# A change to a kernel

A Trainium2 kernel in raw Bass. Each change is traced through the code before it is run; then its result is given, and at the end why.

## The inputs

From the reference program:

~~~python
kernel_name = 'mk_conv_seq_d2_conv_nchw64_r2_2a6a9c'
~~~

The reference program's inputs, by name, type and shape:

~~~text
x: float32 [8, 32, 128, 128]
L0_conv_conv_w: float32 [72, 32]
L0_conv_bn_gamma: float32 [72]
L0_conv_bn_beta: float32 [72]
L0_conv_bn_mean: float32 [72]
L0_conv_bn_var: float32 [72]
L0_conv_lamb_l: float32 [32]
L0_conv_lamb_h: float32 [32]
L0_conv_inside_all: float32 [32, 1, 1]
L1_conv_w1: float32 [32, 32, 20, 20]
~~~

## The kernel

This version passes the check below. Parts that the changes do not touch are left out, as marked.

~~~python
from contextlib import ExitStack
import numpy as np
import concourse.bass as bass
from concourse import mybir
N, C, H = 8, 32, 128
MODES = 20
GROUPS, TAPS = 8, 9
J, Q, S = 4, 3, 2
SQ = S * Q
IDX = SQ + 2
FN = 32
YC = 2 * FN
KT = TAPS + 1
KROWS = GROUPS * TAPS + 2
KPAD = 80
PLANE = SQ * MODES
NB1 = MODES + 1
WIDE = SQ * NB1
ND, NA, NB = 2 * WIDE, 3 * SQ * 8, 4 * WIDE
NTAB = ND + NA + NB
NTERM = 9
HALF = 33
NW = 2 * HALF
NF = MODES + 1
TRIPLES = 12
BPAD = 32
REACH = 4
LOWER = 12
O_LT = 0
O_RU = 2 * YC
O_BAS = O_RU + 4 * FN
O_BT = O_BAS + 3 * WIDE
O_TW = O_BT + N * N
O_LH = O_TW + NW
O_TURN = O_LH + 3 * H
NC128 = O_TURN + S * Q * C
P_A, P_B = 0, C
P_ONE = 2 * C
P_GAMMA, P_BETA, P_MEAN, P_VAR = (P_ONE + 1 + i for i in range(4))
NPAR = P_VAR + 1
def frequency(s, j, q):
    a = min(Q * j + q, MODES // 2)
    return a if s == 0 else (MODES - a) % MODES
def column(s, b):
    return b if s == 0 else (MODES - b) % MODES
def gaussian():
    k = np.exp(-0.5 * np.arange(-REACH, REACH + 1, dtype=np.float32) ** 2)
    return (k / k.sum()).astype(np.float64)
def channel_order():
    return np.arange(C).reshape(2, C // 4, 2).transpose(0, 2, 1).reshape(-1)
def blur_matrix(n):
    k = gaussian()
    m = np.zeros((n, n))
    for o in range(n):
        for i in range(2 * REACH + 1):
            m[o, min(max(o + i - REACH, 0), n - 1)] += k[i]
    return m
def constants():
    th = 2 * np.pi / H
# ... lines 60 to 64 left out
    basis = np.zeros((3, S, Q, NB1))
# ... lines 66 to 115 left out
    taps = np.concatenate([d.reshape(KT, J, ND), f.reshape(KT, J, NA), e.reshape(KT, J, NB)], 2)
    kept = np.concatenate([np.arange(HALF), np.arange(H - HALF, H)])
    tw = np.zeros((2, 2, BPAD, H))
    for b in range(MODES):
        tw[0, 0, b], tw[0, 1, b] = np.cos(th * h * b), -np.sin(th * h * (b + 1))
        tw[1, 0, b], tw[1, 1, b] = -np.sin(th * h * b), -np.cos(th * h * (b + 1))
    rows = blur_matrix(H)
    tw = (tw.reshape(128, H) @ rows.T)[:, kept] * (0.5 / (H * H))
    tw[:, HALF] = 0
    lh = np.zeros((3, 128, H))
    for s in range(3):
        for a in range(MODES + 1):
            lh[s, s * NF + a] = rows @ np.cos(th * h * a)
            lh[s, 64 + s * NF + a] = rows @ np.sin(th * h * a)
    wide = np.zeros((128, NC128), np.float32)
    order = np.arange(C).reshape(C // 2, 2).T.reshape(-1)
    lt = lt.reshape(H // 2, 2, YC).reshape(H // 2, -1)
    wide[:, O_LT:O_RU] = np.concatenate([lt, lt])
    wide[:, O_RU:O_BAS] = ru.reshape(H, -1)
    wide[:, O_BAS:O_BT] = basis.reshape(1, -1)
    wide[:, O_BT:O_TW] = blur_matrix(N).T.reshape(1, -1)
    wide[:, O_TW:O_LH] = tw
    wide[:, O_LH:O_TURN] = lh.reshape(3, 128, H // 2, 2).transpose(1, 0, 3, 2).reshape(128, -1)
    for s in range(S):
        for q in range(Q):
            at = O_TURN + (s * Q + (q if s == 0 else Q - 1 - q)) * C
            wide[q * C:(q + 1) * C, at:at + C] = blur_matrix(C).T[:, order]
    table = np.zeros((KPAD, J * NTAB), np.float32)
    table[:KROWS] = taps.reshape(KT, -1)[[*range(TAPS)] * GROUPS + [TAPS, TAPS // 2]]
    return wide, table
def hartley_conv_kernel(nc, x, wide, taps_table, params, conv_wt, mix_w, out):
    fp32 = mybir.dt.float32
    ALU = mybir.AluOpType
    ACT = mybir.ActivationFunctionType
    AX = mybir.AxisListType
    UNITS = 2
    HC = C // 2
    G1 = 8
    NG1 = C // G1
    def view(ap, *dims):
        return bass.AP(tensor=ap.tensor, offset=ap.offset, ap=[ap.ap[0], *[list(d) for d in dims]])
    def from_(n, least):
        return not isinstance(n, int) or n >= least
    ctx = ExitStack()
    with ctx:
        def sb(name, shape):
            return ctx.enter_context(nc.sbuf_tensor(name, shape, fp32))
        def sem(name):
            return ctx.enter_context(nc.semaphore(name))
        x_ring = sb("x_ring", [128, 2, C // 2, 2, H])
        k_wide = sb("k_wide", [128, NC128])
        table = sb("table", [KPAD, J * NTAB])
        par = sb("par", [KPAD, NPAR])
        conv_sb = sb("conv_sb", [C, GROUPS * TAPS])
        w_sb = sb("w_sb", [128, S * Q * MODES, C])
        y_sb = sb("y_sb", [128, 2, C, 2, FN])
        data = sb("data", [128, 2, IDX, 2, FN])
# ... lines 173 to 182 left out
        idle = sb("idle", [128, 256])
        mixin = sb("mixin", [128, Q * MODES, J, 3, N])
        mixed = sb("mixed", [Q * C, N, S * J, BPAD])
        modes = sb("modes", [128, 2, (C + 2) * NF + 1])
        cols = sb("cols", [128, 2, TRIPLES, NW])
        rows = sb("rows", [128, 2, C // 2, 2, H])
        ps = ctx.enter_context(nc.psum_tensor("ps", [128, 8, 512], fp32))
        consts_in, params_in, table_in, rest_in = map(
            sem, ("consts_in", "params_in", "table_in", "rest_in"))
        weights_in = sem("weights_in")
# ... lines 193 to 199 left out
        zeroed, mixin_dve, mixin_act, mix_done, mixed_act, mixed_dve = map(
            sem, ("zeroed", "mixin_dve", "mixin_act", "mix_done", "mixed_act", "mixed_dve"))
        gaps_zero, turned, modes_act, modes_dve, t_done, cols_act, cols_dve = map(
            sem, ("gaps_zero", "turned", "modes_act", "modes_dve", "t_done", "cols_act", "cols_dve"))
        f_done, rows_act, rows_dve = map(sem, ("f_done", "rows_act", "rows_dve"))
        out_done = [sem(f"out_done{i}") for i in range(2)]
        B_DATA, B_LF, B_COEF = 4, 5, 6
        B_T, B_F = 3, (5, 6, 7)
        B_TURN, B_MIX = 1, 5
        F_LINKS = 7
        WPART = S * Q * MODES // 8
        def const(offset, *dims):
            return view(k_wide[:, offset:offset + 1], *dims)
        block = ctx.enter_context(nc.Block())
        CHUNKS = [(s, r, 6 if s == 0 else 5) for s in range(3) for r in range(2)]
        PLACED = (1, 1, 2, 2, 3, 3)
        ROUND = 3
        @block.sync
        def _(sp):
            row_pairs = x.rearrange("n (k g) h w -> n k (g h w)", g=2).rearrange("n k (q e) -> n q k e", e=2 * H)
            def load(n, g):
                u = n % 2
                if n >= 2:
                    sp.wait_ge(s1_done, (n - 2) * NG1 + g + 1)
                cut = slice(g * G1 // 2, (g + 1) * G1 // 2)
                sp.dma_start(x_ring[:, u, cut, :, :].rearrange("q k r w -> q k (r w)"), row_pairs[n, :, cut, :]
                             ).then_inc(x_in[u * NG1 + g], 16)
            def load_table(j):
                sp.dma_start(table[:, j * NTAB:(j + 1) * NTAB], taps_table[:, j * NTAB:(j + 1) * NTAB]
                             ).then_inc(table_in, 16)
            def load_weights(piece):
                cut = slice(piece * WPART, (piece + 1) * WPART)
                sp.dma_start(w_sb[:, cut, :], mix_w[:, cut, :]).then_inc(weights_in, 16)
            sp.dma_start(k_wide[:, 0:O_BAS], wide[:, 0:O_BAS]).then_inc(consts_in, 16)
            for g in range(NG1):
                load(0, g)
            sp.dma_start(par[:, :], params).then_inc(params_in, 16)
            sp.dma_start(conv_sb[:, :], conv_wt).then_inc(params_in, 16)
            for g in range(NG1):
                load(1, g)
                load_table(g)
            sp.dma_start(k_wide[:, O_BAS:O_TW], wide[:, O_BAS:O_TW]).then_inc(basis_in, 16)
            for n in range(2, N):
                for g in range(NG1):
                    load(n, g)
                    if n in (3, 4):
                        load_weights((n - 3) * NG1 + g)
                if n == 5:
                    sp.dma_start(k_wide[:, O_TW:], wide[:, O_TW:]).then_inc(rest_in, 16)
            by_pair = out.rearrange("n (k g) h w -> n k (g h w)", g=2).rearrange("n k (q e) -> n q k e", e=2 * H)
            def store(n, u):
                for s in range(3):
                    sp.wait_ge(rows_act, n * ROUND + PLACED[2 * s])
                    sp.wait_ge(rows_dve, n * ROUND + PLACED[2 * s])
                    pairs = by_pair[bass.ds(n, 1), :, s:HC:3, :].rearrange("a q k e -> q (a k) e")
                    sp.dma_start(pairs, rows[:, u, s:HC:3, :, :].rearrange("q k r w -> q k (r w)")
                                 ).then_inc(out_done[u], 16)
            for n in range(2):
                store(n, n)
            with sp.Fori(1, N // 2) as it:
                for u in range(2):
                    store(it * 2 + u, u)
            for u in range(2):
                sp.wait_ge(out_done[u], 48 * (N // 2))
        @block.tensor
        def _(pe):
            def keep_busy(count):
                for _ in range(count):
                    nc.tensor.matmul(ps[:, 0, 0:256], idle[:, 0:128], idle[:, :], start=True, stop=True)
            def stage1(n, g):
# ... lines 270 to 274 left out
                for r in range(2):
                    for side in range(2):
                        for odd in range(2):
                            half = slice(odd * 64, odd * 64 + 64)
                            last = nc.tensor.matmul(
# ... lines 280 to 282 left out
                                start=(r == 0), stop=(r == 1))
                last.then_inc(s1_done, 1)
            def stage2(n):
                pe.wait_ge(y_ready, (n + 1) * UNITS)
                if n:
                    pe.wait_ge(data_out, n)
                for part in range(2):
                    for side in range(2):
                        for j in range(J):
                            last = nc.tensor.matmul(
# ... lines 293 to 295 left out
                                start=(side == 0), stop=(side == 1))
                last.then_inc(s2_done, 1)
            def filter_logits(n):
                if n == 0:
                    pe.wait_ge(params_in, 32)
                else:
                    pe.wait_ge(tanh_done, n)
                pe.wait_ge(data_out, n + 1)
                nc.tensor.matmul(ps[0:GROUPS * TAPS, B_LF, 0:1], conv_sb[:, :], data[0:C, n % 2, 0, 0, 0:1],
                                 start=True, stop=True).then_inc(lf_done, 1)
            def coefficients(n):
                if n == 0:
# ... lines 308 to 310 left out
                pe.wait_ge(kb_done, n + 1)
                for bank, lo, size in ((0, 0, ND + NA), (1, ND + NA, NB)):
                    for j in range(J):
                        at = j * NTAB + lo
                        last = nc.tensor.matmul(ps[32 * j:32 * j + 32, B_COEF + bank, 0:size],
                                                kb[0:KROWS, n % 2, :], table[0:KROWS, at:at + size],
                                                start=True, stop=True)
                last.then_inc(coef_done, 1)
            pe.wait_ge(idle_ready, 1)
            keep_busy(3)
# ... lines 321 to 343 left out
            for b in range(MODES):
# ... lines 345 to 351 left out
                if b % 8 == 7 or b == MODES - 1:
                    last.then_inc(mix_done, 1)
            def turn(n):
                if from_(n, 1):
                    pe.wait_ge(modes_act, n)
                    pe.wait_ge(modes_dve, n)
                for s in range(S):
                    for j in range(J):
                        here = [q for q in range(Q) if (Q * j + q <= MODES // 2 if s == 0
                                                        else 0 < Q * j + q < MODES // 2)]
                        a = Q * j + here[0] if s == 0 else MODES - (Q * j + here[-1])
                        first = here[0] if s == 0 else Q - 1 - here[-1]
                        size = len(here) * C
                        for quad in range(4):
                            to = a + quad % 2
                            bank, slot = (0, to) if to < LOWER else (1, to - LOWER)
                            last = nc.tensor.matmul(
                                ps[32 * quad:32 * quad + 32, B_TURN + bank, slot * C:slot * C + size],
                                mixed[:, n, s * J + j, :],
                                k_wide[0:Q * C, O_TURN + (s * Q + first) * C:O_TURN + (s * Q + first) * C + size],
                                start=True, stop=True)
                last.then_inc(turned, 1)
            def await_modes(n):
                pe.wait_ge(modes_act, n + 1)
                pe.wait_ge(modes_dve, n + 1)
                if from_(n, 1):
                    pe.wait_ge(cols_act, n)
                    pe.wait_ge(cols_dve, n)
            def to_columns(n, u):
                for t in range(TRIPLES):
                    first = t // 6 * HC + t % 6 * 3
                    for half in (slice(0, 64), slice(64, 128)):
                        last = nc.tensor.matmul(ps[half, B_T + t // 6, (t % 6) * NW:(t % 6 + 1) * NW],
                                                modes[half, u, first * NF:first * NF + 64],
                                                k_wide[half, O_TW:O_TW + NW], start=True, stop=True)
                    if t in (5, TRIPLES - 1):
                        last.then_inc(t_done, 1)
            def to_rows(n, u, part, next_columns=False):
                if part == 0:
                    pe.wait_ge(cols_act, n + 1)
                    pe.wait_ge(cols_dve, n + 1)
                for k in range(3 * part, 3 * part + 3):
                    s, r, nt = CHUNKS[k]
                    if k >= 3:
                        pe.wait_ge(rows_dve if k % 2 == 0 else rows_act, n * ROUND + PLACED[k - 3])
                    elif from_(n, 1):
                        pe.wait_ge(rows_dve if k % 2 == 0 else rows_act, (n - 1) * ROUND + PLACED[k + 3])
                    if k == 2 and next_columns:
                        await_modes(n + 1)
                    for g in range(2):
                        last = nc.tensor.matmul(ps[64 * g:64 * g + 64, B_F[k % 3], 0:nt * NW],
                                                const(O_LH + s * H + r * H // 2, (1, H // 2)),
                                                cols[:, u, 6 * g:6 * g + nt, :], start=True, stop=True)
                    last.then_inc(f_done, 1)
            keep_busy(2)
            pe.wait_ge(gaps_zero, 1)
            pe.wait_ge(mixed_dve, 1)
            pe.wait_ge(mixed_act, 1)
            turn(0)
            keep_busy(2)
            await_modes(0)
            to_columns(0, 0)
            turn(1)
            for n in range(N):
                to_rows(n, n % 2, 0, next_columns=n + 1 < N)
                if n + 1 < N:
                    to_columns(n + 1, (n + 1) % 2)
                if n + 2 < N:
                    turn(n + 2)
                to_rows(n, n % 2, 1)
        def place_modes(copy, bank, u):
            lo, size = (0, LOWER) if bank == 0 else (LOWER, NF - LOWER)
            return copy(view(modes[:, u, lo:lo + 1], (NF, C), (1, size)),
                        view(ps[:, B_TURN + bank, 0:1], (1, C), (C, size)))
        def place_rows(copy, k, u):
            s, r, nt = CHUNKS[k]
            return copy(view(rows[:, u, s, r, 0:1], (3 * 2 * H, nt), (H - HALF, 2), (1, HALF)),
                        view(ps[:, B_F[k % 3], 0:1], (NW, nt), (HALF, 2), (1, HALF)))
        def unmix(copy, bank):
            b0, nb = bank * 8, min(8, MODES - bank * 8)
            copy(view(mixed[:, 0, 0, b0:b0 + 1], (BPAD, J), (S * J * BPAD, N), (1, nb)),
                 view(ps[0:Q * C, B_MIX + bank, 0:1], (2 * N, J), (1, N), (2 * J * N, nb)))
            skip = 0
            if bank == 0:
                skip = 1
                copy(view(mixed[:, 0, J, 0:1], (BPAD, J), (S * J * BPAD, N)),
                     view(ps[0:Q * C, B_MIX, N:N + 1], (2 * N, J), (1, N)))
            first, at = MODES - b0 - skip, N + skip * 2 * J * N
            return copy(view(mixed[:, 0, J, first:first + 1], (BPAD, J), (S * J * BPAD, N), (-1, nb - skip)),
                        view(ps[0:Q * C, B_MIX + bank, at:at + 1], (2 * N, J), (1, N), (2 * J * N, nb - skip)))
        def place_parts(copy, j):
            part = slice(C * j, C * j + C)
            return copy(view(mixin[part, 0, j, 0, 0:1], (N, 2), (J * 3 * N, Q * MODES), (1, N)),
                        view(acc[part, 0, 0:1], (Q * MODES, 2), (1, Q * MODES), (PLANE, N)))
        def place_minus_odd(j):
            part = slice(C * j, C * j + C)
            return nc.scalar.mul(view(mixin[part, 0, j, 2, 0:1], (J * 3 * N, Q * MODES), (1, N)),
                                 view(acc[part, 0, 0:1], (1, Q * MODES), (PLANE, N)), -1.0)
        @block.scalar
        def _(act):
            def taps(n):
                act.wait_ge(lf_done, n + 1)
                if n == 0:
                    act.wait_ge(gains_done, 2)
                nc.scalar.activation(tap_tanh[0:GROUPS * TAPS, n % 2:n % 2 + 1], ps[0:GROUPS * TAPS, B_LF, 0:1],
                                     ACT.Tanh, bias=bn[0:GROUPS * TAPS, 4:5], scale=bn[0:GROUPS * TAPS, 3:4]
                                     ).then_inc(tanh_done, 1)
                act.wait_ge(tanh_done, n + 1)
                if n >= 2:
                    act.wait_ge(coef_done, n - 1)
                nc.scalar.activation(kb[0:KROWS, n % 2, :], tap_gain[0:KROWS, :], ACT.Copy,
                                     scale=tap_tanh[0:KROWS, n % 2:n % 2 + 1]).then_inc(kb_done, 1)
            act.wait_ge(setup, 2)
            nc.scalar.activation(bn[:, 1:2], bn[:, 0:1], ACT.Sqrt).then_inc(root_done, 1)
            for n in range(N):
                taps(n)
            act.wait_ge(last_share, 1)
            act.wait_ge(zeroed, 2)
            for j in range(J):
                last = place_minus_odd(j)
            last.then_inc(mixin_act, 1)
            act.wait_ge(mix_done, 1)
            unmix(nc.scalar.copy, 0)
            act.wait_ge(mix_done, 3)
            unmix(nc.scalar.copy, 2).then_inc(mixed_act, 1)
            def modes_step(n, u):
                act.wait_ge(turned, n + 1)
                if from_(n, 2):
                    act.wait_ge(t_done, n * 2 - 2)
                place_modes(nc.scalar.copy, 0, u).then_inc(modes_act, 1)
            def cols_step(n, u):
                act.wait_ge(t_done, n * 2 + 1)
                nc.scalar.copy(cols[:, u, 0:6, :], ps[:, B_T, 0:6 * NW]).then_inc(cols_act, 1)
            def rows_step(n, u, it, chunks):
                if from_(it, 1) and chunks[0] < 3:
                    act.wait_ge(out_done[u], it * 48)
                for k in chunks:
                    act.wait_ge(f_done, n * 6 + k + 1)
                    place_rows(nc.scalar.copy, k, u).then_inc(
                        rows_act, 1)
            def write_step(n, u, it):
                rows_step(n, u, it, (0, 2))
                cols_step(n + 1, 1 - u)
                modes_step(n + 2, u)
                rows_step(n, u, it, (4,))
            modes_step(0, 0)
            cols_step(0, 0)
            modes_step(1, 1)
            for n in (0, 1):
                write_step(n, n, 0)
            with act.Fori(1, N // 2 - 1) as it:
                for u in range(2):
                    write_step(it * 2 + u, u, it)
            rows_step(N - 2, 0, N // 2 - 1, (0, 2))
            cols_step(N - 1, 1)
            rows_step(N - 2, 0, N // 2 - 1, (4,))
            rows_step(N - 1, 1, N // 2 - 1, (0, 2, 4))
        @block.vector
        def _(dve):
            tt, tr = nc.vector.tensor_tensor, nc.vector.tensor_reduce
            nc.vector.memset(idle[:, :], 0.5).then_inc(idle_ready, 1)
            def prepare():
                col = lambda at: par[:, at:at + 1]
                nc.vector.memset(tap_tanh[:, :], 1.0).then_inc(setup, 1)
                dve.wait_ge(params_in, 32)
                nc.vector.tensor_scalar(bn[:, 0:1], col(P_VAR), 1e-5, None, ALU.add).then_inc(setup, 1)
                nc.vector.scalar_tensor_tensor(tap_gain[:, :], par[:, P_A:P_A + C], col(P_ONE), par[:, P_B:P_B + C],
                                               op0=ALU.add, op1=ALU.mult).then_inc(gains_done, 1)
                dve.wait_ge(root_done, 1)
                nc.vector.reciprocal(bn[:, 2:3], bn[:, 1:2]).then_inc(setup, 1)
                dve.wait_ge(setup, 3)
                tt(bn[:, 0:1], col(P_GAMMA), bn[:, 2:3], ALU.mult).then_inc(setup, 1)
# ... lines 524 to 528 left out
            def turn_y(n, unit):
                dve.wait_ge(s1_done, n * NG1 + 2 * unit + 2)
                if n >= 2 and unit == 0:
                    dve.wait_ge(s2_done, n - 1)
                half = C // 2
                nc.vector.transpose(
                    view(y_sb[:, n % 2, unit * half, 0, 0:1], (1, half * YC)),
                    view(ps[:, 2 * unit, 0:1], (1, half * YC))).then_inc(y_ready, 1)
            def turn_data(n):
                dve.wait_ge(s2_done, n + 1)
                if n >= 2:
                    dve.wait_ge(lf_done, n - 1)
                nc.vector.transpose(
                    view(data[:, n % 2, 0, 0, 0:1], (FN, 2), (2 * FN, IDX), (1, FN)),
                    view(ps[:, B_DATA, 0:1], (C * IDX, 2), (1, IDX), (IDX, C))).then_inc(data_out, 1)
            def combine_products(m):
                entry = lambda i, part, f, *dims: view(data[:, m % 2, i, part, f:f + 1], *dims)
# ... lines 546 to 550 left out
                tt(view(prod_a[:, 0, 4:5], (8, 3 * SQ), (2, 2), (1, 2)),
                   entry(SQ, 0, NB1, (0, 3 * SQ), (2 * FN, 2), (1, 2)),
                   low(ND + 4, (8, 3 * SQ), (2, 2), (1, 2)), ALU.mult).then_inc(f_step, 1)
                if m:
                    dve.wait_ge(parts_done, m)
# ... lines 556 to 558 left out
                tt(view(terms[:, 2, 0:1], (WIDE, 4), (NB1, SQ), (1, NB1)),
                   entry(SQ, 0, 0, (FN, 4), (0, SQ), (1, NB1)),
                   view(ps[:, B_COEF + 1, 0:1], (WIDE, 4), (NB1, SQ), (1, NB1)), ALU.mult).then_inc(coef_used, 1)
            def combine_edges(m):
                base = m * F_LINKS
                dve.wait_ge(f_step, base + 1)
                tr(coef_a[:, :], prod_a[:, :, :], AX.X, ALU.add).then_inc(f_step, 1)
                dve.wait_ge(f_step, base + 2)
                tt(view(terms[:, 6, 0:1], (NB1, 3 * SQ), (1, NB1)), view(coef_a[:, 0:1], (1, 3 * SQ), (0, NB1)),
                   const(O_BAS, (NB1, 3 * SQ), (1, NB1)), ALU.mult).then_inc(f_step, 1)
            def combine_sum(m):
                base = m * F_LINKS
# ... lines 571 to 585 left out
                for part, op in ((0, ALU.subtract), (1, ALU.add)):
                    last = tt(view(parts[:, m % 2, part, 0:1], (MODES, Q), (1, MODES)), low, high, op)
                last.then_inc(parts_done, 1)
            turn_y(0, 0)
            turn_y(0, 1)
# ... lines 591 to 613 left out
            for k in np.flatnonzero(share):
                last = nc.vector.scalar_tensor_tensor(
                    acc[:, int(k), :], view(parts[:, 1, 0, 0:1], (1, PLANE)), float(share[k]), acc[:, int(k), :],
                    op0=ALU.mult, op1=ALU.add)
            last.then_inc(last_share, 1)
            dve.wait_ge(last_share, 1)
            dve.wait_ge(zeroed, 2)
            for j in range(J):
                last = place_parts(nc.vector.tensor_copy, j)
            last.then_inc(mixin_dve, 1)
            for quad in range(4):
                bank, slot = (1, NF - 1 - LOWER) if quad % 2 == 0 else (0, 0)
                last = nc.vector.memset(ps[32 * quad:32 * quad + 32, B_TURN + bank, slot * C:slot * C + C], 0.0)
            last.then_inc(gaps_zero, 1)
            dve.wait_ge(mix_done, 2)
            unmix(nc.vector.tensor_copy, 1).then_inc(mixed_dve, 1)
            def modes_step(n, u):
                dve.wait_ge(turned, n + 1)
                if from_(n, 2):
                    dve.wait_ge(t_done, n * 2 - 2)
                place_modes(nc.vector.tensor_copy, 1, u).then_inc(modes_dve, 1)
            def cols_step(n, u):
                dve.wait_ge(t_done, n * 2 + 2)
                nc.vector.tensor_copy(cols[:, u, 6:TRIPLES, :],
                                      ps[:, B_T + 1, 0:(TRIPLES - 6) * NW]).then_inc(cols_dve, 1)
            def rows_step(n, u, it, chunks):
                if from_(it, 1) and chunks[0] < 3:
                    dve.wait_ge(out_done[u], it * 48)
                for k in chunks:
                    dve.wait_ge(f_done, n * 6 + k + 1)
                    place_rows(nc.vector.tensor_copy, k, u).then_inc(
                        rows_dve, 1)
            def write_step(n, u, it):
                rows_step(n, u, it, (1,))
                cols_step(n + 1, 1 - u)
                modes_step(n + 2, u)
                rows_step(n, u, it, (3, 5))
            modes_step(0, 0)
            cols_step(0, 0)
            modes_step(1, 1)
            for n in (0, 1):
                write_step(n, n, 0)
            with dve.Fori(1, N // 2 - 1) as it:
                for u in range(2):
                    write_step(it * 2 + u, u, it)
            rows_step(N - 2, 0, N // 2 - 1, (1,))
            cols_step(N - 1, 1)
            rows_step(N - 2, 0, N // 2 - 1, (3, 5))
            rows_step(N - 1, 1, N // 2 - 1, (1, 3, 5))
        @block.gpsimd
        def _(pool):
            tt = nc.gpsimd.tensor_tensor
            nc.gpsimd.memset(mixin[:, :, :, :, :], 0.0)
            nc.gpsimd.memset(mixed[:, :, :, :], 0.0).then_inc(zeroed, 1)
            nc.gpsimd.memset(modes[:, :, :], 0.0)
            nc.gpsimd.memset(rows[:, :, :, :, :], 0.0).then_inc(zeroed, 1)
            pool.wait_ge(basis_in, 16)
            def spread_step(n, u):
                pool.wait_ge(parts_done, n + 1)
                lo = max(n - REACH, 0) if isinstance(n, int) else 0
                src = view(parts[:, u, 0, 0:1], (0, N - lo), (1, PLANE))
                weight = view(k_wide[:, bass.ds(n * N + (O_BT + lo), 1)], (1, N - lo), (0, PLANE))
                if not from_(n, 1):
                    tt(acc[:, :, :], src, weight, ALU.mult).then_inc(acc_done, 1)
                    return
                pool.wait_ge(acc_done, n)
                tt(spread[:, lo:, :], src, weight, ALU.mult).then_inc(spread_done, 1)
                pool.wait_ge(spread_done, n)
                tt(acc[:, lo:, :], acc[:, lo:, :], spread[:, lo:, :], ALU.add).then_inc(acc_done, 1)
            spread_step(0, 0)
            with pool.Fori(0, N // 2 - 2) as it:
                for m, u in ((it * 2 + 1, 1), (it * 2 + 2, 0)):
                    spread_step(m, u)
            spread_step(N - 3, 1)
            spread_step(N - 2, 0)
def kernel(**inputs):
    import concourse.bacc as bacc
    from concourse.bass_utils import run_bass_kernel_spmd
    wide, table = constants()
# ... lines 693 to 703 left out
        at, own = slice(g * TAPS, (g + 1) * TAPS), slice(g * C // GROUPS, (g + 1) * C // GROUPS)
# ... lines 705 to 713 left out
    for at, k in ((P_GAMMA, "bn_gamma"), (P_BETA, "bn_beta"), (P_MEAN, "bn_mean"), (P_VAR, "bn_var")):
# ... lines 715 to 724 left out
    args = [nc.dram_tensor(k, a.shape, mybir.dt.from_np(a.dtype), kind="ExternalInput").ap()
            for k, a in arrays.items()]
    out = nc.dram_tensor("out", (N, C, H, H), mybir.dt.float32, kind="ExternalOutput").ap()
# ... lines 728 to 731 left out
~~~

## The check

Each version is built for the chip and then run in the instruction-level simulator with its race detector on. The run must end, and the outputs must be finite and agree with the reference within bounds. A version can fail by a data race, a semaphore race, a deadlock, NaN or inf, wrong values, a read of memory that it has not written, or a refusal by the build. The simulator fills memory that was never written with NaN and refuses most reads of bytes that still belong to an earlier tile.

## Change 1, to the kernel above

~~~diff
--- before.py
+++ after.py
@@ -1,4 +1,5 @@
 from contextlib import ExitStack
+import itertools
 import numpy as np
 import concourse.bass as bass
 from concourse import mybir
@@ -19,21 +20,22 @@
 ND, NA, NB = 2 * WIDE, 3 * SQ * 8, 4 * WIDE
 NTAB = ND + NA + NB
 NTERM = 9
+NROW = 912
 HALF = 33
 NW = 2 * HALF
 NF = MODES + 1
-TRIPLES = 12
+SLOTS = C // 2
 BPAD = 32
 REACH = 4
 LOWER = 12
 O_LT = 0
 O_RU = 2 * YC
 O_BAS = O_RU + 4 * FN
-O_BT = O_BAS + 3 * WIDE
+O_BT = O_BAS + 384
 O_TW = O_BT + N * N
 O_LH = O_TW + NW
-O_TURN = O_LH + 3 * H
-NC128 = O_TURN + S * Q * C
+O_TURN = O_LH + H
+NC128 = O_TURN + S * Q * C + 14
 P_A, P_B = 0, C
 P_ONE = 2 * C
 P_GAMMA, P_BETA, P_MEAN, P_VAR = (P_ONE + 1 + i for i in range(4))
@@ -122,27 +124,26 @@
     rows = blur_matrix(H)
     tw = (tw.reshape(128, H) @ rows.T)[:, kept] * (0.5 / (H * H))
     tw[:, HALF] = 0
-    lh = np.zeros((3, 128, H))
-    for s in range(3):
-        for a in range(MODES + 1):
-            lh[s, s * NF + a] = rows @ np.cos(th * h * a)
-            lh[s, 64 + s * NF + a] = rows @ np.sin(th * h * a)
+    lh = np.zeros((2, 2, FN, H))
+    for a in range(NF):
+        lh[:, 0, a] = rows @ np.cos(th * h * a)
+        lh[:, 1, a] = rows @ np.sin(th * h * a)
     wide = np.zeros((128, NC128), np.float32)
     order = np.arange(C).reshape(C // 2, 2).T.reshape(-1)
     lt = lt.reshape(H // 2, 2, YC).reshape(H // 2, -1)
     wide[:, O_LT:O_RU] = np.concatenate([lt, lt])
     wide[:, O_RU:O_BAS] = ru.reshape(H, -1)
-    wide[:, O_BAS:O_BT] = basis.reshape(1, -1)
+    wide[:, O_BAS:O_BAS + 3 * WIDE] = basis.reshape(1, -1)
     wide[:, O_BT:O_TW] = blur_matrix(N).T.reshape(1, -1)
     wide[:, O_TW:O_LH] = tw
-    wide[:, O_LH:O_TURN] = lh.reshape(3, 128, H // 2, 2).transpose(1, 0, 3, 2).reshape(128, -1)
+    wide[:, O_LH:O_TURN] = lh.reshape(128, H // 2, 2).transpose(0, 2, 1).reshape(128, -1)
     for s in range(S):
         for q in range(Q):
             at = O_TURN + (s * Q + (q if s == 0 else Q - 1 - q)) * C
             wide[q * C:(q + 1) * C, at:at + C] = blur_matrix(C).T[:, order]
-    table = np.zeros((KPAD, J * NTAB), np.float32)
-    table[:KROWS] = taps.reshape(KT, -1)[[*range(TAPS)] * GROUPS + [TAPS, TAPS // 2]]
-    return wide, table
+    table = np.zeros((KPAD, J, NROW), np.float32)
+    table[:KROWS, :, :NTAB] = taps[[*range(TAPS)] * GROUPS + [TAPS, TAPS // 2]]
+    return wide, table.reshape(KPAD, -1)
 def hartley_conv_kernel(nc, x, wide, taps_table, params, conv_wt, mix_w, out):
     fp32 = mybir.dt.float32
     ALU = mybir.AluOpType
@@ -164,7 +165,7 @@
             return ctx.enter_context(nc.semaphore(name))
         x_ring = sb("x_ring", [128, 2, C // 2, 2, H])
         k_wide = sb("k_wide", [128, NC128])
-        table = sb("table", [KPAD, J * NTAB])
+        table = sb("table", [KPAD, J * NROW])
         par = sb("par", [KPAD, NPAR])
         conv_sb = sb("conv_sb", [C, GROUPS * TAPS])
         w_sb = sb("w_sb", [128, S * Q * MODES, C])
@@ -184,7 +185,7 @@
         mixin = sb("mixin", [128, Q * MODES, J, 3, N])
         mixed = sb("mixed", [Q * C, N, S * J, BPAD])
         modes = sb("modes", [128, 2, (C + 2) * NF + 1])
-        cols = sb("cols", [128, 2, TRIPLES, NW])
+        cols = sb("cols", [128, 2, SLOTS, NW])
         rows = sb("rows", [128, 2, C // 2, 2, H])
         ps = ctx.enter_context(nc.psum_tensor("ps", [128, 8, 512], fp32))
         consts_in, params_in, table_in, rest_in = map(
@@ -201,19 +202,26 @@
             sem, ("zeroed", "mixin_dve", "mixin_act", "mix_done", "mixed_act", "mixed_dve"))
         gaps_zero, turned, modes_act, modes_dve, t_done, cols_act, cols_dve = map(
             sem, ("gaps_zero", "turned", "modes_act", "modes_dve", "t_done", "cols_act", "cols_dve"))
-        f_done, rows_act, rows_dve = map(sem, ("f_done", "rows_act", "rows_dve"))
-        out_done = [sem(f"out_done{i}") for i in range(2)]
+        f_act, f_dve, rows_act, rows_dve = map(sem, ("f_act", "f_dve", "rows_act", "rows_dve"))
+        out_done = [sem(f"out_done{i}") for i in range(4)]
         B_DATA, B_LF, B_COEF = 4, 5, 6
-        B_T, B_F = 3, (5, 6, 7)
+        B_F = ((5, 6), (7, 0))
         B_TURN, B_MIX = 1, 5
         F_LINKS = 7
         WPART = S * Q * MODES // 8
         def const(offset, *dims):
             return view(k_wide[:, offset:offset + 1], *dims)
         block = ctx.enter_context(nc.Block())
-        CHUNKS = [(s, r, 6 if s == 0 else 5) for s in range(3) for r in range(2)]
-        PLACED = (1, 1, 2, 2, 3, 3)
-        ROUND = 3
+        SHARES = ((0, 7, 3, 0), (7, 13, 4, 0), (13, 16, B_TURN + 1, (NF - LOWER) * C))
+        SLOT_ORDER = (*range(7), *range(13, 16), *range(7, 13))
+        ROUND = 4
+        def column_bank(slot):
+            for lo, hi, bank, at in SHARES:
+                if slot < hi:
+                    return bank, at + (slot - lo) * NW
+        def keep_columns(copy, share, u):
+            lo, hi, bank, at = SHARES[share]
+            return copy(cols[:, u, lo:hi, :], ps[:, bank, at:at + (hi - lo) * NW])
         @block.sync
         def _(sp):
             row_pairs = x.rearrange("n (k g) h w -> n k (g h w)", g=2).rearrange("n k (q e) -> n q k e", e=2 * H)
@@ -225,7 +233,7 @@
                 sp.dma_start(x_ring[:, u, cut, :, :].rearrange("q k r w -> q k (r w)"), row_pairs[n, :, cut, :]
                              ).then_inc(x_in[u * NG1 + g], 16)
             def load_table(j):
-                sp.dma_start(table[:, j * NTAB:(j + 1) * NTAB], taps_table[:, j * NTAB:(j + 1) * NTAB]
+                sp.dma_start(table[:, j * NROW:(j + 1) * NROW], taps_table[:, j * NROW:(j + 1) * NROW]
                              ).then_inc(table_in, 16)
             def load_weights(piece):
                 cut = slice(piece * WPART, (piece + 1) * WPART)
@@ -247,20 +255,15 @@
                 if n == 5:
                     sp.dma_start(k_wide[:, O_TW:], wide[:, O_TW:]).then_inc(rest_in, 16)
             by_pair = out.rearrange("n (k g) h w -> n k (g h w)", g=2).rearrange("n k (q e) -> n q k e", e=2 * H)
-            def store(n, u):
-                for s in range(3):
-                    sp.wait_ge(rows_act, n * ROUND + PLACED[2 * s])
-                    sp.wait_ge(rows_dve, n * ROUND + PLACED[2 * s])
-                    pairs = by_pair[bass.ds(n, 1), :, s:HC:3, :].rearrange("a q k e -> q (a k) e")
-                    sp.dma_start(pairs, rows[:, u, s:HC:3, :, :].rearrange("q k r w -> q k (r w)")
-                                 ).then_inc(out_done[u], 16)
-            for n in range(2):
-                store(n, n)
-            with sp.Fori(1, N // 2) as it:
-                for u in range(2):
-                    store(it * 2 + u, u)
-            for u in range(2):
-                sp.wait_ge(out_done[u], 48 * (N // 2))
+            for n in range(N):
+                for m in range(2):
+                    sp.wait_ge(rows_act, n * ROUND + 2 * m + 2)
+                    sp.wait_ge(rows_dve, n * ROUND + 2 * m + 2)
+                    part = slice(m * HC // 2, (m + 1) * HC // 2)
+                    sp.dma_start(by_pair[n, :, part, :], rows[:, n % 2, part, :, :].rearrange("q k r w -> q k (r w)")
+                                 ).then_inc(out_done[n % 2 * 2 + m], 16)
+            for half in out_done:
+                sp.wait_ge(half, 16 * (N // 2))
         @block.tensor
         def _(pe):
             def keep_busy(count):
@@ -311,7 +314,7 @@
                 pe.wait_ge(kb_done, n + 1)
                 for bank, lo, size in ((0, 0, ND + NA), (1, ND + NA, NB)):
                     for j in range(J):
-                        at = j * NTAB + lo
+                        at = j * NROW + lo
                         last = nc.tensor.matmul(ps[32 * j:32 * j + 32, B_COEF + bank, 0:size],
                                                 kb[0:KROWS, n % 2, :], table[0:KROWS, at:at + size],
                                                 start=True, stop=True)
@@ -355,78 +358,85 @@
                 if from_(n, 1):
                     pe.wait_ge(modes_act, n)
                     pe.wait_ge(modes_dve, n)
-                for s in range(S):
-                    for j in range(J):
+                for low in range(2):
+                    if low == 1 and n:
+                        pe.wait_ge(cols_dve, 2 * n - 1)
+                    for s, j, quad in itertools.product(range(S), range(J), range(4)):
                         here = [q for q in range(Q) if (Q * j + q <= MODES // 2 if s == 0
                                                         else 0 < Q * j + q < MODES // 2)]
                         a = Q * j + here[0] if s == 0 else MODES - (Q * j + here[-1])
                         first = here[0] if s == 0 else Q - 1 - here[-1]
                         size = len(here) * C
-                        for quad in range(4):
-                            to = a + quad % 2
-                            bank, slot = (0, to) if to < LOWER else (1, to - LOWER)
+                        to = a + quad % 2
+                        bank, slot = (0, to) if to < LOWER else (1, to - LOWER)
+                        if bank == low:
                             last = nc.tensor.matmul(
                                 ps[32 * quad:32 * quad + 32, B_TURN + bank, slot * C:slot * C + size],
                                 mixed[:, n, s * J + j, :],
                                 k_wide[0:Q * C, O_TURN + (s * Q + first) * C:O_TURN + (s * Q + first) * C + size],
                                 start=True, stop=True)
                 last.then_inc(turned, 1)
-            def await_modes(n):
+            def to_columns(n):
+                u = n % 2
                 pe.wait_ge(modes_act, n + 1)
                 pe.wait_ge(modes_dve, n + 1)
-                if from_(n, 1):
-                    pe.wait_ge(cols_act, n)
-                    pe.wait_ge(cols_dve, n)
-            def to_columns(n, u):
-                for t in range(TRIPLES):
-                    first = t // 6 * HC + t % 6 * 3
-                    for half in (slice(0, 64), slice(64, 128)):
-                        last = nc.tensor.matmul(ps[half, B_T + t // 6, (t % 6) * NW:(t % 6 + 1) * NW],
-                                                modes[half, u, first * NF:first * NF + 64],
-                                                k_wide[half, O_TW:O_TW + NW], start=True, stop=True)
-                    if t in (5, TRIPLES - 1):
+                for slot in SLOT_ORDER:
+                    if n and slot == 0:
+                        pe.wait_ge(cols_act, n)
+                    if n and slot == 7:
+                        pe.wait_ge(cols_dve, 2 * n)
+                    bank, at = column_bank(slot)
+                    for c2 in range(2):
+                        place = (slot // 4 % 2) * HC + 2 * (slot // 8 * 4 + slot % 4) + c2
+                        for part in range(2):
+                            half = slice(part * 64, part * 64 + 64)
+                            quad = (c2 * 2 + part) * 32
+                            last = nc.tensor.matmul(ps[quad:quad + 32, bank, at:at + NW],
+                                                    modes[half, u, place * NF:place * NF + FN],
+                                                    k_wide[half, O_TW:O_TW + NW], start=True, stop=True)
+                    if slot in (6, 15, 12):
                         last.then_inc(t_done, 1)
-            def to_rows(n, u, part, next_columns=False):
-                if part == 0:
+            def to_rows(n, m):
+                u = n % 2
+                if m == 0:
                     pe.wait_ge(cols_act, n + 1)
-                    pe.wait_ge(cols_dve, n + 1)
-                for k in range(3 * part, 3 * part + 3):
-                    s, r, nt = CHUNKS[k]
-                    if k >= 3:
-                        pe.wait_ge(rows_dve if k % 2 == 0 else rows_act, n * ROUND + PLACED[k - 3])
-                    elif from_(n, 1):
-                        pe.wait_ge(rows_dve if k % 2 == 0 else rows_act, (n - 1) * ROUND + PLACED[k + 3])
-                    if k == 2 and next_columns:
-                        await_modes(n + 1)
+                    pe.wait_ge(cols_dve, 2 * n + 2)
+                for r in range(2):
+                    group = n * ROUND + 2 * m + r
+                    if group >= 2:
+                        pe.wait_ge(rows_act, group - 1)
+                        pe.wait_ge(rows_dve, group - 1)
                     for g in range(2):
-                        last = nc.tensor.matmul(ps[64 * g:64 * g + 64, B_F[k % 3], 0:nt * NW],
-                                                const(O_LH + s * H + r * H // 2, (1, H // 2)),
-                                                cols[:, u, 6 * g:6 * g + nt, :], start=True, stop=True)
-                    last.then_inc(f_done, 1)
+                        first = m * 8 + g * 4
+                        for c2 in range(2):
+                            half = slice(c2 * 64, c2 * 64 + 64)
+                            mm = nc.tensor.matmul(ps[64 * g:64 * g + 64, B_F[r][c2], 0:4 * NW],
+                                                  k_wide[half, O_LH + r * H // 2:O_LH + (r + 1) * H // 2],
+                                                  cols[half, u, first:first + 4, :], start=True, stop=True)
+                            if g == 1:
+                                mm.then_inc(f_act if c2 == 0 else f_dve, 1)
             keep_busy(2)
             pe.wait_ge(gaps_zero, 1)
             pe.wait_ge(mixed_dve, 1)
             pe.wait_ge(mixed_act, 1)
             turn(0)
             keep_busy(2)
-            await_modes(0)
-            to_columns(0, 0)
+            to_columns(0)
             turn(1)
             for n in range(N):
-                to_rows(n, n % 2, 0, next_columns=n + 1 < N)
+                to_rows(n, 0)
                 if n + 1 < N:
-                    to_columns(n + 1, (n + 1) % 2)
+                    to_columns(n + 1)
                 if n + 2 < N:
                     turn(n + 2)
-                to_rows(n, n % 2, 1)
+                to_rows(n, 1)
         def place_modes(copy, bank, u):
             lo, size = (0, LOWER) if bank == 0 else (LOWER, NF - LOWER)
             return copy(view(modes[:, u, lo:lo + 1], (NF, C), (1, size)),
                         view(ps[:, B_TURN + bank, 0:1], (1, C), (C, size)))
-        def place_rows(copy, k, u):
-            s, r, nt = CHUNKS[k]
-            return copy(view(rows[:, u, s, r, 0:1], (3 * 2 * H, nt), (H - HALF, 2), (1, HALF)),
-                        view(ps[:, B_F[k % 3], 0:1], (NW, nt), (HALF, 2), (1, HALF)))
+        def place_rows(copy, n, m, r, c2):
+            return copy(view(rows[:, n % 2, m * HC // 2 + c2, r, 0:1], (2 * 2 * H, 4), (H - HALF, 2), (1, HALF)),
+                        view(ps[:, B_F[r][c2], 0:1], (NW, 4), (HALF, 2), (1, HALF)))
         def unmix(copy, bank):
             b0, nb = bank * 8, min(8, MODES - bank * 8)
             copy(view(mixed[:, 0, 0, b0:b0 + 1], (BPAD, J), (S * J * BPAD, N), (1, nb)),
@@ -474,38 +484,33 @@
             unmix(nc.scalar.copy, 0)
             act.wait_ge(mix_done, 3)
             unmix(nc.scalar.copy, 2).then_inc(mixed_act, 1)
-            def modes_step(n, u):
+            def modes_step(n):
                 act.wait_ge(turned, n + 1)
-                if from_(n, 2):
-                    act.wait_ge(t_done, n * 2 - 2)
-                place_modes(nc.scalar.copy, 0, u).then_inc(modes_act, 1)
-            def cols_step(n, u):
-                act.wait_ge(t_done, n * 2 + 1)
-                nc.scalar.copy(cols[:, u, 0:6, :], ps[:, B_T, 0:6 * NW]).then_inc(cols_act, 1)
-            def rows_step(n, u, it, chunks):
-                if from_(it, 1) and chunks[0] < 3:
-                    act.wait_ge(out_done[u], it * 48)
-                for k in chunks:
-                    act.wait_ge(f_done, n * 6 + k + 1)
-                    place_rows(nc.scalar.copy, k, u).then_inc(
-                        rows_act, 1)
-            def write_step(n, u, it):
-                rows_step(n, u, it, (0, 2))
-                cols_step(n + 1, 1 - u)
-                modes_step(n + 2, u)
-                rows_step(n, u, it, (4,))
-            modes_step(0, 0)
-            cols_step(0, 0)
-            modes_step(1, 1)
-            for n in (0, 1):
-                write_step(n, n, 0)
-            with act.Fori(1, N // 2 - 1) as it:
-                for u in range(2):
-                    write_step(it * 2 + u, u, it)
-            rows_step(N - 2, 0, N // 2 - 1, (0, 2))
-            cols_step(N - 1, 1)
-            rows_step(N - 2, 0, N // 2 - 1, (4,))
-            rows_step(N - 1, 1, N // 2 - 1, (0, 2, 4))
+                if n >= 2:
+                    act.wait_ge(t_done, n * 3 - 3)
+                place_modes(nc.scalar.copy, 0, n % 2).then_inc(modes_act, 1)
+            def cols_step(n):
+                if n >= 2:
+                    act.wait_ge(f_act, (n - 1) * ROUND)
+                    act.wait_ge(f_dve, (n - 1) * ROUND)
+                act.wait_ge(t_done, n * 3 + 1)
+                keep_columns(nc.scalar.copy, 0, n % 2).then_inc(cols_act, 1)
+            def rows_step(n, m):
+                if n >= 2:
+                    act.wait_ge(out_done[n % 2 * 2 + m], n // 2 * 16)
+                for r in range(2):
+                    act.wait_ge(f_act, n * ROUND + 2 * m + r + 1)
+                    place_rows(nc.scalar.copy, n, m, r, 0).then_inc(rows_act, 1)
+            modes_step(0)
+            cols_step(0)
+            modes_step(1)
+            for n in range(N):
+                rows_step(n, 0)
+                if n + 1 < N:
+                    cols_step(n + 1)
+                if n + 2 < N:
+                    modes_step(n + 2)
+                rows_step(n, 1)
         @block.vector
         def _(dve):
             tt, tr = nc.vector.tensor_tensor, nc.vector.tensor_reduce
@@ -627,39 +632,35 @@
             last.then_inc(gaps_zero, 1)
             dve.wait_ge(mix_done, 2)
             unmix(nc.vector.tensor_copy, 1).then_inc(mixed_dve, 1)
-            def modes_step(n, u):
+            def modes_step(n):
                 dve.wait_ge(turned, n + 1)
-                if from_(n, 2):
-                    dve.wait_ge(t_done, n * 2 - 2)
-                place_modes(nc.vector.tensor_copy, 1, u).then_inc(modes_dve, 1)
-            def cols_step(n, u):
-                dve.wait_ge(t_done, n * 2 + 2)
-                nc.vector.tensor_copy(cols[:, u, 6:TRIPLES, :],
-                                      ps[:, B_T + 1, 0:(TRIPLES - 6) * NW]).then_inc(cols_dve, 1)
-            def rows_step(n, u, it, chunks):
-                if from_(it, 1) and chunks[0] < 3:
-                    dve.wait_ge(out_done[u], it * 48)
-                for k in chunks:
-                    dve.wait_ge(f_done, n * 6 + k + 1)
-                    place_rows(nc.vector.tensor_copy, k, u).then_inc(
-                        rows_dve, 1)
-            def write_step(n, u, it):
-                rows_step(n, u, it, (1,))
-                cols_step(n + 1, 1 - u)
-                modes_step(n + 2, u)
-                rows_step(n, u, it, (3, 5))
-            modes_step(0, 0)
-            cols_step(0, 0)
-            modes_step(1, 1)
-            for n in (0, 1):
-                write_step(n, n, 0)
-            with dve.Fori(1, N // 2 - 1) as it:
-                for u in range(2):
-                    write_step(it * 2 + u, u, it)
-            rows_step(N - 2, 0, N // 2 - 1, (1,))
-            cols_step(N - 1, 1)
-            rows_step(N - 2, 0, N // 2 - 1, (3, 5))
-            rows_step(N - 1, 1, N // 2 - 1, (1, 3, 5))
+                if n >= 2:
+                    dve.wait_ge(t_done, n * 3 - 3)
+                place_modes(nc.vector.tensor_copy, 1, n % 2).then_inc(modes_dve, 1)
+            def cols_step(n):
+                if n >= 2:
+                    dve.wait_ge(f_act, (n - 1) * ROUND)
+                    dve.wait_ge(f_dve, (n - 1) * ROUND)
+                dve.wait_ge(t_done, n * 3 + 2)
+                keep_columns(nc.vector.tensor_copy, 2, n % 2).then_inc(cols_dve, 1)
+                dve.wait_ge(t_done, n * 3 + 3)
+                keep_columns(nc.vector.tensor_copy, 1, n % 2).then_inc(cols_dve, 1)
+            def rows_step(n, m):
+                if n >= 2:
+                    dve.wait_ge(out_done[n % 2 * 2 + m], n // 2 * 16)
+                for r in range(2):
+                    dve.wait_ge(f_dve, n * ROUND + 2 * m + r + 1)
+                    place_rows(nc.vector.tensor_copy, n, m, r, 1).then_inc(rows_dve, 1)
+            modes_step(0)
+            cols_step(0)
+            modes_step(1)
+            for n in range(N):
+                rows_step(n, 0)
+                if n + 1 < N:
+                    cols_step(n + 1)
+                if n + 2 < N:
+                    modes_step(n + 2)
+                rows_step(n, 1)
         @block.gpsimd
         def _(pool):
             tt = nc.gpsimd.tensor_tensor
~~~

### Trace

1. Hunks in order.
- Constants: `NROW` = 912 pads each table row group, `SLOTS` = 16 replaces `TRIPLES`, `O_BT` moves to `O_BAS + 384`, `lh` shrinks to one H-wide block, and 14 columns of padding follow.
- `constants()`: `lh` becomes (2, 2, 32, H) and `table` becomes (80, 4, 912).
- Buffers: `table` and `cols` grow, `k_wide` shrinks.
- Semaphores: `f_act` and `f_dve` replace `f_done`; `out_done` goes from 2 to 4.
- Banks: `B_F` = ((5,6),(7,0)). `SHARES` puts columns in banks 3, 4 and the tail of bank 2.
- sync: stores are unrolled, two halves per image.
- PE: `turn` is split by bank; `to_columns` and `to_rows` are rewritten.
- ACT and DVE: the step functions are rewritten and the loops unrolled.

2. Constant layout. 3*WIDE = 3*6*21 = 378, within 384; `basis.reshape(1, -1)` has 3*2*3*21 = 378 values and goes to `O_BAS:O_BAS + 3 * WIDE`. Offsets are O_RU 128, O_BAS 256, O_BT 640, O_TW 704, O_LH 770, O_TURN 898, and NC128 = 898+192+14 = 1104. NTAB = 252+144+504 = 900, within 912. The index list has 9*8+2 = 74 = KROWS rows, so `table[:KROWS, :, :NTAB]` fits. The DMA `load_table` and the matmul's `at = j * NROW + lo` use the same stride. The shapes agree.

3. Space. `k_wide` loses 236 floats, `table` gains 48 and `cols` gains 2*4*66 = 528, a net growth of 1360 bytes per partition. The printed buffers total near 167 KB. Some allocations are left out, but the growth is small.

4. Does the channel mapping survive? `order` puts channel 2k+g at place 16g+k. `place` = (slot//4 % 2)*16 + 2*(slot//8*4 + slot%4) + c2, so slot 0 with c2=1 gives place 1, slot 4 gives place 16, slot 15 with c2=1 gives 16+14+1 = 31. Thus g = slot//4 % 2 and k = 8m+2i+c2. `to_rows` takes `first = m * 8 + g * 4`, four slots, into partitions 64g. `place_rows` begins at pair 8m+c2 with stride 2*2*H, two pairs: k = 8m+c2+2i. All 16 pairs are hit once for each r.

5. Contraction. `quad = (c2 * 2 + part) * 32` makes cols partition 64*c2+32*part+a. `lh` reshaped to 128 rows has cos at part 0 and sin at part 1, with the same order. Its transpose puts column r*64 + h//2, which is the slice `O_LH + r * H // 2`. The stationary `modes[..., place*21 : +32]` spills 11 columns into the next place; these meet zero `lh` rows. Place 31 ends at 683, inside 34*21+1 = 715, and the tail was zeroed by gpsimd. So the extra terms are finite times zero.

6. Does share 2 collide with the turned planes in bank 2? It starts at 9*32 = 288 and ends at 288+198 = 486, under 512. For `turn`, s=1, j=0 gives a = 18, size 2, odd quad `to` = 19: slots 7 and 8, ending at 288. The zeroed gap is slot 8 on even quads, 256 to 288. Columns do not overlap. Each matmul has start=True and accumulates nothing; the Trainium skill on PSUM says first_mm clears bits, not data, so the gap zeros stay.

7. Bank conflicts in bank 2. PE writes columns there after `modes_dve >= n + 1`, so DVE's mode copy for image n has finished. Then `turn(n+1)` writes low=1 after `cols_dve >= 2*(n+1)-1`. DVE's `cols_step(n)` copies share 2 first, making cols_dve 2n+1. At n=0 that is 1, met after t_done 2.
Does `to_columns(n)` need its own wait for share 2 of n-1 at slot 13? `turn(n)` precedes it on PE and already waited for 2n-1. This closes for n=1, for a middle n=4 (value 7), and for n=7 (value 13).

8. Banks 3 and 4. Slot 0 waits `cols_act >= n`, and slot 7 waits `cols_dve >= 2 * n`, both copies of n-1. `t_done` rises at slots 6, 15 and 12 in issue order: 3n+1 is bank 3, 3n+2 is bank 2, 3n+3 is bank 4. ACT waits for the first, DVE for the second and third, so each copy reads a bank PE has finished. One increment on the last matmul suffices, since the Trainium skill on TensorE says matmuls complete in program order.

9. Row banks. Group 4n+2m+r uses `B_F[r]`, last used by group-2, whose copy makes rows_act and rows_dve equal group-1; both are awaited. f_act follows g=1, c2=0, after which PE writes only the other bank of the pair. ACT reads 5 or 7, DVE 6 or 0. The two row tiles write different banks here, and in `to_columns` part 0 goes to quadrants 0 and 2, part 1 to 1 and 3, so within each of the two functions different row tiles never share a bank and quadrant. Bank 0's other PE user, `keep_busy`, is finished before the loop and has no reader.

10. Earlier owners of 5 to 7. `unmix` on ACT and DVE reads them; PE waits `mixed_act` and `mixed_dve` before `turn(0)`. Ordered.

11. SBUF reuse. `modes[n%2]` is rewritten after t_done 3n-3, which is all of `to_columns(n-2)`. `cols[n%2]` is rewritten after f_act and f_dve reach 4(n-1), which is all four groups of n-2. For n=2 that is 4, for n=7 it is 24. The first fills need no such wait.

12. Stores. rows_act and rows_dve reach 4n+2m+2 after both r copies. Writers at n>=2 wait `out_done[n%2*2+m] >= n//2*16`: n=2 wants 16, n=6 wants 48. Only one DMA per semaphore is in flight, because the next store waits for copies that waited on the previous one. The final value is 64 = 16*4. The zeroed middle columns are ordered by ACT's and DVE's `zeroed` wait.

13. Deadlock. PE: turn 0, columns 0, turn 1, then rows(n,0), columns(n+1), turn(n+2), rows(n,1). `columns(n+1)` needs `modes_step(n+1)`, done in iteration n-1, before rows(n-1,1). `turn(n+2)` needs cols_dve 2n+3, whose copy comes behind `rows_step(n, 0)` on DVE and itself waits for f counts of 4n and t_done 3n+5; rows(n,0) and slots 13 to 15 are issued before that wait. Copies for rows(n,1) come after `modes_step(n+2)`, whose `turned` value n+3 comes before rows(n,1) on PE. At n=6 and n=7 the guards drop matching pieces on all engines. No cycle.

14. Left-out parts of coefficients, stage1, stage2, constants and kernel cannot be inspected; the printed consumers agree with the new offsets. In `keep_columns` the [slots, 66] destination against a flat source is the form of the removed `cols[:, u, 0:6, :]` copies.

15. Forecast: no fault was met. The riskiest new access is the share of bank 2 between columns and turned planes, closed by `pe.wait_ge(cols_dve, 2 * n - 1)` with `modes_dve >= n + 1`. A pass is expected.

Verdict before the run: it passes the check (chance of passing: 88 in 100).

### Result

The version passed the check. It also gave the right result on a Trainium2 chip.

## Why change 1 passed

A near version failed with a data race:

~~~text
PsumBankConflict: PSUM bank conflict (core 0): PE WRITE(ps) and the earlier DVE READ(ps) both use PSUM bank 2, partitions 0-31, and nothing orders them: the earlier instruction is DVE instruction #147 and engine PE is only synchronized with DVE instructions through #145.
Prior Instruction I-2382 : DVE TensorCopy wait:S[t_done]>=3 out=[dt.float32@cols_set+858:[[2112, 128], [1, 198]]] in=[dt.float32@ps_set+1312:[[4096, 128], [1, 198]]]  update:S[cols_dve]++1
[cut]
~~~

From that version to this one (the hunks that bear on the fault; one other is left out):

~~~diff
--- before.py
+++ after.py
@@ -212,5 +213,6 @@
             return view(k_wide[:, offset:offset + 1], *dims)
         block = ctx.enter_context(nc.Block())
-        SHARES = ((0, 7, 3, 0), (7, 13, 4, 0), (13, 16, 2, (NF - LOWER) * C))
+        SHARES = ((0, 7, 3, 0), (7, 13, 4, 0), (13, 16, B_TURN + 1, (NF - LOWER) * C))
+        SLOT_ORDER = (*range(7), *range(13, 16), *range(7, 13))
         ROUND = 4
         def column_bank(slot):
@@ -357,6 +359,8 @@
                     pe.wait_ge(modes_act, n)
                     pe.wait_ge(modes_dve, n)
-                for s in range(S):
-                    for j in range(J):
+                for low in range(2):
+                    if low == 1 and n:
+                        pe.wait_ge(cols_dve, 2 * n - 1)
+                    for s, j, quad in itertools.product(range(S), range(J), range(4)):
                         here = [q for q in range(Q) if (Q * j + q <= MODES // 2 if s == 0
                                                         else 0 < Q * j + q < MODES // 2)]
@@ -364,7 +368,7 @@
                         first = here[0] if s == 0 else Q - 1 - here[-1]
                         size = len(here) * C
-                        for quad in range(4):
-                            to = a + quad % 2
-                            bank, slot = (0, to) if to < LOWER else (1, to - LOWER)
+                        to = a + quad % 2
+                        bank, slot = (0, to) if to < LOWER else (1, to - LOWER)
+                        if bank == low:
                             last = nc.tensor.matmul(
                                 ps[32 * quad:32 * quad + 32, B_TURN + bank, slot * C:slot * C + size],
@@ -377,5 +381,5 @@
                 pe.wait_ge(modes_act, n + 1)
                 pe.wait_ge(modes_dve, n + 1)
-                for slot in range(SLOTS):
+                for slot in SLOT_ORDER:
                     if n and slot == 0:
                         pe.wait_ge(cols_act, n)
@@ -391,5 +395,5 @@
                                                     modes[half, u, place * NF:place * NF + FN],
                                                     k_wide[half, O_TW:O_TW + NW], start=True, stop=True)
-                    if slot in (6, 12, 15):
+                    if slot in (6, 15, 12):
                         last.then_inc(t_done, 1)
             def to_rows(n, m):
@@ -397,6 +401,4 @@
                 if m == 0:
                     pe.wait_ge(cols_act, n + 1)
-                    pe.wait_ge(cols_dve, 2 * n + 1)
-                else:
                     pe.wait_ge(cols_dve, 2 * n + 2)
                 for r in range(2):
@@ -641,7 +643,7 @@
                     dve.wait_ge(f_dve, (n - 1) * ROUND)
                 dve.wait_ge(t_done, n * 3 + 2)
+                keep_columns(nc.vector.tensor_copy, 2, n % 2).then_inc(cols_dve, 1)
+                dve.wait_ge(t_done, n * 3 + 3)
                 keep_columns(nc.vector.tensor_copy, 1, n % 2).then_inc(cols_dve, 1)
-                dve.wait_ge(t_done, n * 3 + 3)
-                keep_columns(nc.vector.tensor_copy, 2, n % 2).then_inc(cols_dve, 1)
             def rows_step(n, m):
                 if n >= 2:
~~~

Bank 2 now holds two things: the turned planes in columns 0 to 287 and column share 2 in 288 to 485. Disjoint columns do not help. The Trainium skill on PSUM says two engines may not use one bank × quadrant at once, whatever the addresses, and the message applies that rule.

The delicate pair is DVE's share 2 copy of image n against the bank 2 matmuls of `turn(n+1)`. `pe.wait_ge(cols_dve, 2 * n - 1)` inside `turn` separates them. It means "share 2 copied" because DVE copies share 2 before share 1. PE writes slots 13 to 15 before 7 to 12, so the share is ready at t_done 3n+2.

The near version lacks that wait and copies share 2 last. Its message shows this copy for image 0: t_done>=3, cols offset 858 = 13*66, ps offset 1312 = 1024+288. PE was synchronized with DVE only through #145, likely the mode copy behind `modes_dve`. The PE instruction is cut off; `turn(1)` is the likely one. The near version on a chip: not run.

The new copy order also explains `cols_dve` 2n+2 before the first `to_rows`: slot 7 lies in share 1, which is now copied second.

The trace in hindsight. The forecast was right. Step 7 decided it: the waits 1, 7 and 13 for n = 1, 4 and 7 are the share 2 copies of images 0, 3 and 6.

Step 9 is false in "Bank 0's other PE user, `keep_busy`". `turn_y` reads `ps[:, 2 * unit, 0:1]` over 16*64 = 1024 floats, so unit 0 covers banks 0 and 1, and that stage 1 output also lives in bank 0. Stage 2's `pe.wait_ge(y_ready, (n + 1) * UNITS)` orders those reads before the later PE writes.

Step 14 names some of the left-out parts. The runs settle its doubt about the unseen consumers of the new offsets.

To carry over. When a change puts a second tenant in a PSUM bank, check that each engine's next write to the bank waits for the other engine's last read of any column there, and that the awaited count names that copy in the actual copy order.
